# A change to a kernel

A Trainium2 kernel in raw Bass. Each change is traced through the code before it is run; then its result is given, and at the end why.

## The inputs

From the reference program:

~~~python
kernel_name = 'mk_gnn_preln_d4_gnn_r8_049a5c'
~~~

The reference program's inputs, by name, type and shape:

~~~text
x: float32 [12500, 64]
src: int32 [412500]
dst: int32 [412500]
edge_attr_32: float32 [412500, 32]
edge_type_8: int32 [412500]
edge_weight1: float32 [412500, 1]
L0_gnn_W: float32 [64, 64]
L0_gnn_b: float32 [64]
L1_gnn_u: float32 [16, 1]
L1_gnn_W1: float32 [97, 128]
L1_gnn_b1: float32 [128]
L1_gnn_W2: float32 [128, 64]
L1_gnn_b2: float32 [64]
L2_gnn_weight_r: float32 [8, 64, 64]
L3_gnn_attn_l: float32 [64]
L3_gnn_attn_r: float32 [64]
~~~

## The kernel

This version passes the check below. Parts that the changes do not touch are left out, as marked.

~~~python
import concourse.bass as bass
from concourse import mybir
from contextlib import ExitStack
P = 128
D = 64
A = 32
HID = 128
LOW = -1.7e38
F32 = mybir.dt.float32
BF16 = mybir.dt.bfloat16
I32 = mybir.dt.int32
ALU = mybir.AluOpType
ACT = mybir.ActivationFunctionType
AX = mybir.AxisListType.X
class Steps:
    def __init__(self, engine, sem):
        self.engine, self.sem, self.count = engine, sem, 0
    def done(self, instruction):
        self.count += 1
        instruction.then_inc(self.sem, 1)
        self.engine.wait_ge(self.sem, self.count)
def build(nc, x, src, dst, etype, weight, attr, W0, b0, u, W1, b1, W2, b2, Wr, attn_l, attn_r, out, L):
    J = src.shape[1]
    NCH = J // L
    EP = P * J
    N = out.shape[0]
    HT = x.shape[0] // P
    NP = HT * P
    R = Wr.shape[0]
    TG = 7
    NG = HT // TG
    HL = L // 2
    FM = D + 2
    assert NCH % 6 == 0 and HT % TG == 0 and L % 2 == 0 and NP > N
    h_table = nc.dram_tensor("h_table", [NP, D], F32, kind="Internal").ap()
    rel_table = nc.dram_tensor("rel_table", [R * NP, D], F32, kind="Internal").ap()
    att_table = nc.dram_tensor("att_table", [NP, D + 1], F32, kind="Internal").ap()
    rel_index = nc.dram_tensor("rel_index", [P, J], I32, kind="Internal").ap()
    er_table = nc.dram_tensor("er_table", [NP, 1], F32, kind="Internal").ap()
    er_start = nc.dram_tensor("er_start", [EP + NP, 1], F32, kind="Internal").ap()
    scan_wsum = nc.dram_tensor("scan_wsum", [EP + 1, D], F32, kind="Internal").ap()
    scan_pool = nc.dram_tensor("scan_pool", [EP + 1, D], F32, kind="Internal").ap()
    scan_rel = nc.dram_tensor("scan_rel", [EP + 1, D], F32, kind="Internal").ap()
    scan_att = nc.dram_tensor("scan_att", [EP + 1, FM], F32, kind="Internal").ap()
    by_src = nc.dram_tensor("by_src", [EP + 2, A + 1], F32, kind="Internal").ap()
    ctx = ExitStack()
    with ctx:
        def sb(name, shape, dt=F32, c=ctx):
            return c.enter_context(nc.sbuf_tensor(name, shape, dt))
        def ps(name, shape, dt=F32, c=ctx):
            return c.enter_context(nc.psum_tensor(name, shape, dt))
        phase_sems = []
        def semaphore(name, c=None):
            if c is None:
                return ctx.enter_context(nc.semaphore(name))
            phase_sems.append(c.enter_context(nc.semaphore(name)))
            return phase_sems[-1]
        def clear_semaphores():
            used = list(phase_sems)
            phase_sems.clear()
            with nc.Block() as block:
                @block.sync
                def _(sp):
                    for s in used:
                        sp.sem_clear(s)
        def phase(c):
            c.callback(clear_semaphores)
            return c.enter_context(nc.Block())
        X = sb("X", [P, HT, D])
        H = sb("H", [P, HT, D])
# ... lines 71 to 82 left out
        TP = 2 * TG
        NPC = HT // TP
        def tiles(a, g):
            return a[:, g * TG:(g + 1) * TG]
        def group_wide(a, g, n):
            return tiles(a, g).unsqueeze(2).to_broadcast([P, TG, n])
        class GroupNorm:
            def __init__(self, dve, st, square, s_var, s_root):
                self.dve, self.st, self.square, self.s_var, self.s_root = dve, st, square, s_var, s_root
            def centre(self, g):
                v, st, xg, hg = nc.vector, self.st, tiles(X, g), tiles(H, g)
                mean, var = tiles(stat[:, 0, :], g), tiles(stat[:, 1, :], g)
                st.done(v.tensor_reduce(mean, xg, AX, ALU.add))
                st.done(v.scalar_tensor_tensor(hg, mean.unsqueeze(2).to_broadcast([P, TG, D]), -1.0 / D, xg, ALU.mult, ALU.add))
                st.done(v.tensor_tensor(self.square[:], hg, hg, ALU.mult))
                st.done(v.tensor_reduce(var, self.square[:], AX, ALU.add))
                v.tensor_scalar(var, var, 1.0 / D, 1e-5, ALU.mult, ALU.add).then_inc(self.s_var, 1)
            def scale(self, g, into):
                root = tiles(stat[:, 2, :], g)
                self.dve.wait_ge(self.s_root, g + 1)
                self.st.done(nc.vector.reciprocal(root, root))
                return nc.vector.scalar_tensor_tensor(into, tiles(H, g), 0.0, root.unsqueeze(2).to_broadcast([P, TG, D]), ALU.max, ALU.mult)
        def group_root(act, g, s_var, s_root):
            act.wait_ge(s_var, g + 1)
            nc.scalar.activation(tiles(stat[:, 2, :], g), tiles(stat[:, 1, :], g), ACT.Sqrt).then_inc(s_root, 1)
        with ExitStack() as c:
# ... lines 109 to 113 left out
            s_types, s_index = semaphore("types_loaded", c), semaphore("index_ready", c)
            s_x = [semaphore(f"x_loaded{n}", c) for n in range(NPC)]
            s_made, s_filled, s_steps, s_var, s_root, s_h, s_table = (
                semaphore(n, c) for n in
# ... lines 118 to 120 left out
            def _(pool):
                nc.gpsimd.iota(iota_i[:], [[1, P]], base=0, channel_multiplier=0,
                               allow_small_or_imprecise_dtypes=True).then_inc(s_made, 1)
                nc.gpsimd.memset(ident[:], 1.0).then_inc(s_made, 1)
                nc.gpsimd.memset(below_b[:], 1.0).then_inc(s_made, 1)
                pool.wait_ge(s_made, 3)
                nc.gpsimd.affine_select(out=ident[:], in_=ident[:], compare_op=ALU.is_equal, fill=0.0, base=0,
                                        pattern=[[1, P]], channel_multiplier=-1).then_inc(s_made, 1)
                nc.gpsimd.affine_select(out=below_b[:], in_=below_b[:], compare_op=ALU.is_gt, fill=0.0, base=0,
                                        pattern=[[1, P]], channel_multiplier=-1).then_inc(s_made, 1)
# ... lines 131 to 149 left out
            def _(act):
                act.dma_start(types[:], etype).then_inc(s_types, 16)
                act.dma_start(sources[:], src).then_inc(s_types, 16)
                for g in range(NG):
                    group_root(act, g, s_var, s_root)
                act.wait_ge(s_index, 1)
                act.dma_start(rel_index, types[:]).then_inc(s_table, 16)
# ... lines 157 to 172 left out
        def gathered_layer(kind, table, width, rows_out, c0, c1, counts=None, pooled=False, ahead=None):
            F = FM if kind == "att" else D
            NAME = f"{kind}{c0}"
            NL = 3 if kind == "rel" else 4
            NC = c1 - c0
            SIDE = J // NC
            HG = SIDE // HL
            with ExitStack() as c:
                def slots(name, shape, dt=F32):
                    return [sb(f"{NAME}_{name}{s}", shape, dt, c) for s in range(2)]
                def sem(name):
                    return semaphore(f"{NAME}_{name}", c)
                G = ([ahead["rows"], sb(f"{NAME}_G1", [P, L, width], F32, c)] if ahead else slots("G", [P, L, width]))
                S = slots("S", [P, L, F])
                idx = slots("idx", [P, L], I32)
                keys = slots("keys", [P, L + 1], I32)
                same = slots("same", [P, L])
                loaded = [sem(f"loaded{s}") for s in range(2)]
                gathered = [ahead["gathered"] if ahead and s == 0 else semaphore(f"{NAME}_gathered{s}") for s in range(2)]
                stored = [sem(f"stored{s}") for s in range(2)]
                same_ready, scanned, issuing = sem("same_ready"), sem("scanned"), sem("issuing")
                PRIMED = 3 if kind == "att" else 2
                if kind == "wsum":
                    wt = slots("wt", [P, L])
                    weighed = sem("weighed")
                if counts:
                    by, count = counts
                    side_keys = slots("side_keys", [P, SIDE], I32)
                    parts_i = sb(f"{NAME}_parts_i", [P, 2, SIDE], I32, c)
                    parts = sb(f"{NAME}_parts", [P, 2, SIDE], BF16, c)
                    low = slots("low", [P, HL, P], BF16)
                    high = slots("high", [P, HL, HT], BF16)
                    zero_b = sb(f"{NAME}_zero_b", [P, P], BF16, c)
                    C = ps(f"{NAME}_C", [P, 512], c=c)
# ... lines 207 to 209 left out
                if pooled:
                    prow = sb("pool_row", [P, SIDE + 1, A + 1], F32, c)
                    pS = sb("pool_S", [P, SIDE, 2 * A], F32, c)
                    psame = sb("pool_same", [P, SIDE], F32, c)
                    pcut = sb("pool_cut", [P, SIDE], F32, c)
                    pstate = sb("pool_state", [P, 2 * A], F32, c)
                    prow_loaded, psame_ready, pcut_ready, pscanned, pstate_ready, pstored = (
                        sem(n) for n in ("prow_loaded", "psame_ready", "pcut_ready", "pscanned", "pstate_ready", "pstored"))
                if kind == "att":
                    er_in = slots("er_in", [P, L])
                    er = slots("er", [P, L])
                    cut = slots("cut", [P, L])
                    score = slots("score", [P, L])
                    top = slots("top", [P, L + 1])
                    held = slots("held", [P, L])
                    ex = slots("ex", [P, 2, L])
                    er_first = sb("er_first", [P, 1], F32, c)
                    key_first = sb("key_first", [P, 1], I32, c)
                    er_fetched, key_loaded = semaphore("er_fetched"), sem("key_loaded")
                    att_step, ex_ready, exped = sem("att_step"), sem("ex_ready"), sem("exped")
                block = phase(c)
                by_part = lambda flat: flat.rearrange("(p j) -> p j", p=P)
                key_cols = lambda off, at, n: by_part(dst[off:EP + off])[:, bass.ds(at, n)]
                sorted_rows = lambda off: by_src[off:EP + off, :].rearrange("(p j) f -> p j f", p=P)
                @block.sync
                def _(sp):
                    if kind == "att":
                        sp.dma_start(key_first[:], by_part(dst[1:1 + EP])[:, 0:1], allow_slow_non_contiguous=True).then_inc(key_loaded, 16)
                    with sp.Fori(0, NC // 2) as i:
                        for s in range(2):
                            at = (2 * i + (s + c0)) * L
                            sp.wait_ge(scanned, 2 * i + s + PRIMED - 1)
                            sp.dma_start(idx[s][:], (rel_index if kind == "rel" else src)[:, bass.ds(at, L)]).then_inc(loaded[s], 16)
                            sp.dma_start(keys[s][:, 0:L], key_cols(0, at, L)).then_inc(loaded[s], 16)
                            sp.dma_start(keys[s][:, L:L + 1], key_cols(1, at + L - 1, 1), allow_slow_non_contiguous=True).then_inc(loaded[s], 16)
                            if kind == "wsum":
                                sp.dma_start(wt[s][:], weight[:, bass.ds(at, L)]).then_inc(loaded[s], 16)
                            if kind == "att":
                                sp.dma_start(er_in[s][:], er_start[0:EP, :].rearrange("(p j) o -> p (j o)", p=P)[:, bass.ds(at, L)]).then_inc(loaded[s], 16)
                            side = (2 * i + s) * SIDE
                            if counts:
                                sp.wait_ge(parted, 2 * i + s + 1)
                                sp.dma_start(side_keys[s][:], src[:, bass.ds(side, SIDE)] if by == "src" else key_cols(1, side, SIDE)
                                             ).then_inc(side_loaded[s], 16)
                            if pooled:
                                sp.wait_ge(pscanned, 2 * i + s + 1)
                                sp.dma_start(prow[:, 0:SIDE, :], sorted_rows(0)[:, bass.ds(side, SIDE), :]).then_inc(prow_loaded, 16)
                                sp.dma_start(prow[:, SIDE:SIDE + 1, :], sorted_rows(1)[:, bass.ds(side + SIDE - 1, 1), :]).then_inc(prow_loaded, 16)
                @block.gpsimd
                def _(pool):
# ... lines 260 to 264 left out
                    def gather(i, s):
                        pool.wait_ge(loaded[s], 16 * NL * i + 16 * NL)
                        pool.wait_ge(scanned, 2 * i + s + PRIMED - 1)
                        pool.sem_inc(issuing, 1)
                        for j in range(L):
                            pool.indirect_dma_start(
                                out=G[s][:, j, :], out_offset=None, in_=table,
                                in_offset=bass.IndirectOffsetOnAxis(ap=idx[s][:, j:j + 1], axis=0)
                            ).then_inc(gathered[s], 16)
# ... lines 274 to 279 left out
                def _(dve):
                    v = nc.vector
                    def count_side(i, s):
                        k = 2 * i + s
                        dve.wait_ge(side_loaded[s], 16 * i + 16)
                        v.tensor_scalar(parts_i[:, 0, :], side_keys[s][:], 127, None, ALU.bitwise_and)
                        v.tensor_scalar(parts_i[:, 1, :], side_keys[s][:], 7, None, ALU.logical_shift_right).then_inc(split, 1)
                        dve.wait_ge(split, k + 1)
                        v.tensor_copy(parts[:], parts_i[:]).then_inc(parted, 1)
                        dve.wait_ge(parted, k + 3)
                        for g in range(HG):
                            n, b = 2 * HG * i + s * HG + g, (s * HG + g) % 2
# ... lines 292 to 294 left out
                            v.tensor_tensor(low[b][:], iota(P), part(0, P), ALU.is_equal)
                            v.tensor_tensor(high[b][:], iota(HT), part(1, HT), ALU.is_equal).then_inc(oh_ready, 1)
                    def pool_side(i, s):
                        k = 2 * i + s
                        dve.wait_ge(prow_loaded, 32 * k + 32)
                        v.tensor_tensor(psame[:], prow[:, 1:SIDE + 1, A], prow[:, 0:SIDE, A], ALU.is_equal).then_inc(psame_ready, 1)
                        dve.wait_ge(psame_ready, k + 1)
                        v.tensor_scalar(pcut[:], psame[:], -LOW, LOW, ALU.mult, ALU.add).then_inc(pcut_ready, 1)
                        dve.wait_ge(pcut_ready, k + 1)
                        dve.wait_ge(pstored, 16 * k + 16)
                        dve.wait_ge(pstate_ready, k + 1)
                        for f in range(2 * A):
                            top_f = f >= A
                            last = v.tensor_tensor_scan(
                                pS[:, :, f], (pcut if top_f else psame)[:], prow[:, 1:SIDE + 1, f % A], pstate[:, f:f + 1],
                                ALU.add if top_f else ALU.mult, ALU.max if top_f else ALU.add)
                        last.then_inc(pscanned, 1)
                        dve.wait_ge(pscanned, k + 2)
                        v.tensor_copy(pstate[:], pS[:, SIDE - 1, :]).then_inc(pstate_ready, 1)
                    if c0 == 0:
                        v.memset(S[1][:, L - 1, :], 0.0).then_inc(scanned, 1)
                    else:
                        v.tensor_copy(S[1][:, L - 1, :], wsum_state[:]).then_inc(scanned, 1)
                    if kind == "att":
                        v.memset(top[1][:, L:L + 1], LOW).then_inc(scanned, 1)
                        dve.wait_ge(er_fetched, 16)
                        v.tensor_copy(er[1][:, L - 1:L], er_first[:]).then_inc(scanned, 1)
                    else:
                        v.memset(S[0][:, L - 1, :], 0.0).then_inc(scanned, 1)
# ... lines 324 to 327 left out
                    if pooled:
                        v.memset(pstate[:, 0:A], 0.0)
                        v.memset(pstate[:, A:], LOW).then_inc(pstate_ready, 1)
                        dve.sem_inc(pscanned, 1)
                    with dve.Fori(0, NC // 2) as i:
                        for s in range(2):
# ... lines 334 to 336 left out
                            if pooled:
                                pool_side(i, s)
                            dve.wait_ge(loaded[s], 16 * NL * i + 16 * NL)
                            v.tensor_tensor(same[s][:], keys[s][:, 1:L + 1], keys[s][:, 0:L], ALU.is_equal).then_inc(same_ready, 1)
                            dve.wait_ge(gathered[s], 16 * L * (i + 1))
                            dve.wait_ge(stored[s], 16 * i + 16)
                            dve.wait_ge(same_ready, k + 1)
                            if kind == "wsum":
                                v.tensor_tensor(G[s][:], G[s][:], wt[s][:].unsqueeze(2).to_broadcast([P, L, D]), ALU.mult).then_inc(weighed, 1)
                                dve.wait_ge(weighed, k + 1)
                            dve.wait_ge(scanned, k + PRIMED)
                            if kind == "att":
                                v.tensor_tensor_scan(er[s][:], same[s][:], er_in[s][:], er[1 - s][:, L - 1:L], ALU.mult, ALU.add)
                                v.tensor_scalar(cut[s][:], same[s][:], -LOW, LOW, ALU.mult, ALU.add)
                                v.tensor_copy(top[s][:, 0:1], top[1 - s][:, L:L + 1]).then_inc(att_step, 1)
                                dve.wait_ge(att_step, 5 * k + 1)
                                v.tensor_tensor(held[s][:], G[s][:, :, D], er[s][:], ALU.add).then_inc(att_step, 1)
                                dve.wait_ge(att_step, 5 * k + 2)
                                v.scalar_tensor_tensor(score[s][:], held[s][:], 0.2, held[s][:], ALU.mult, ALU.max).then_inc(att_step, 1)
                                dve.wait_ge(att_step, 5 * k + 3)
                                v.tensor_tensor_scan(top[s][:, 1:L + 1], cut[s][:], score[s][:], top[s][:, 0:1], ALU.add, ALU.max).then_inc(att_step, 1)
                                dve.wait_ge(att_step, 5 * k + 4)
                                v.tensor_tensor(held[s][:], top[s][:, 0:L], cut[s][:], ALU.add).then_inc(att_step, 1)
                                dve.wait_ge(att_step, 5 * k + 5)
                                v.tensor_tensor(ex[s][:, 0, :], held[s][:], top[s][:, 1:L + 1], ALU.subtract)
                                v.tensor_tensor(ex[s][:, 1, :], score[s][:], top[s][:, 1:L + 1], ALU.subtract)
                                v.tensor_copy(S[s][:, :, D + 1], top[s][:, 1:L + 1]).then_inc(ex_ready, 1)
                                dve.wait_ge(exped, k + 1)
                                v.tensor_tensor(G[s][:, :, 0:D], G[s][:, :, 0:D], ex[s][:, 1, :].unsqueeze(2).to_broadcast([P, L, D]), ALU.mult).then_inc(ex_ready, 1)
                                dve.wait_ge(ex_ready, 2 * k + 2)
                                v.tensor_tensor_scan(S[s][:, :, D], ex[s][:, 0, :], ex[s][:, 1, :], S[1 - s][:, L - 1, D:D + 1], ALU.mult, ALU.add)
                            keep = ex[s][:, 0, :] if kind == "att" else same[s][:]
                            for f in range(D):
                                last = v.tensor_tensor_scan(S[s][:, :, f], keep, G[s][:, :, f], S[1 - s][:, L - 1, f:f + 1], ALU.mult, ALU.add)
                            last.then_inc(scanned, 1)
# ... lines 372 to 378 left out
                def _(act):
# ... lines 380 to 383 left out
                    with act.Fori(0, NC // 2) as i:
                        for s in range(2):
                            if pooled:
                                act.wait_ge(pscanned, 2 * i + s + 2)
                                act.dma_start(scan_pool[0:EP, :].rearrange("(p j) f -> p j f", p=P)[:, bass.ds((2 * i + s) * SIDE, SIDE), :],
                                              pS[:]).then_inc(pstored, 16)
                            if kind == "att":
                                act.wait_ge(ex_ready, 4 * i + 2 * s + 1)
                                nc.scalar.activation(ex[s][:], ex[s][:], ACT.Exp).then_inc(exped, 1)
                            act.wait_ge(scanned, 2 * i + s + 1 + PRIMED)
                            act.dma_start(rows_out[0:EP, :].rearrange("(p j) f -> p j f", p=P)[:, bass.ds((2 * i + (s + c0)) * L, L), :],
                                          S[s][:]).then_inc(stored[s], 16)
# ... lines 396 to 415 left out
        def places(by, count, first, end, base):
            with ExitStack() as c:
# ... lines 418 to 422 left out
                s_ones, s_sum, s_steps = (semaphore(f"{n}_{by}", c) for n in ("ones_made", "prefix_ready", "place_steps"))
# ... lines 424 to 443 left out
                def _(pe):
                    pe.wait_ge(s_ones, 1)
                    nc.tensor.matmul(within[:, 0:HT], below_b[:], count[:], start=True, stop=True)
                    nc.tensor.matmul(total[:, 0:HT], ones[:], count[:], start=True, stop=True).then_inc(s_sum, 1)
        def scatter_by_source(ahead):
            AHEAD = 4
            with ExitStack() as c:
                def slots(name, shape, dt=F32, n=2):
                    return [sb(f"sort_{name}{s}", shape, dt, c) for s in range(n)]
                def sem(name):
                    return semaphore(f"sort_{name}", c)
# ... lines 455 to 474 left out
                scattered = [semaphore(f"scattered{s}") for s in range(2)]
# ... lines 476 to 482 left out
                PIECES = 10 if L % 20 == 0 else L // 2
                PIECE, EVERY = L // PIECES, L // 2 // PIECES
                END = NCH * L
                @block.sync
                def _(sp):
                    sp.dma_start(ahead["index"][:], src[:, NCH // 3 * L:(NCH // 3 + 1) * L]).then_inc(index_loaded, 16)
                    with sp.Fori(0, NCH // 2) as i:
                        for s in range(2):
                            at = (2 * i + s) * L
                            sp.wait_ge(rows_ready, 2 * i + s + 1)
                            sp.wait_ge(parted, 2 * i + s + 1)
                            sp.dma_start(keys[s][:], src[:, bass.ds(at, L)]).then_inc(loaded[s], 16)
                            sp.dma_start(feat[s][:], attr.rearrange("(p j) f -> p j f", p=P)[:, bass.ds(at, L), :]).then_inc(loaded[s], 16)
                @block.gpsimd
                def _(pool):
                    def issue(k, s, n):
                        pool.wait_ge(rows_ready, k + 3)
                        pool.wait_ge(place_ready, k + 2)
                        pool.sem_inc(issuing, 1)
                        for j in range(L):
                            pool.indirect_dma_start(
                                out=by_src, out_offset=bass.IndirectOffsetOnAxis(ap=place_i[s][:, j:j + 1], axis=0),
                                in_=row[s][:, j, :], in_offset=None).then_inc(scattered[s], 16)
                            if j == L // 4 and n is not None:
                                pool.wait_ge(scattered[1 - s], 16 * L * n)
                                pool.sem_inc(rows_used, 1)
# ... lines 509 to 524 left out
                def _(dve):
                    v = nc.vector
                    def mask(t, q):
                        dve.wait_ge(same_low, t + AHEAD)
                        v.tensor_tensor(before[q % 4][:], pS[q % 2][:, 0:P], below_b[:], ALU.mult).then_inc(before_ready, 1)
                    def pick(t, q, s):
                        dve.wait_ge(summed, t + AHEAD)
                        dve.wait_ge(placed, t - 1 + AHEAD)
                        v.tensor_tensor_reduce(out=junk[q % 2][:], in0=pG[q % 3][:, 0:HT], in1=high[q % 6][:], scale=1.0, scalar=0.0,
                                               op0=ALU.mult, op1=ALU.add, accum_out=place[s][:, q:q + 1]).then_inc(placed, 1)
                    def hand_on(k, t, s):
                        dve.wait_ge(placed, t + 1 + AHEAD)
                        dve.wait_ge(rows_used, k + 2)
                        v.tensor_copy(place_i[s][:], place[s][:]).then_inc(place_ready, 1)
# ... lines 539 to 549 left out
                    with dve.Fori(0, NCH // 2) as i:
                        for s in range(2):
                            k = 2 * i + s
                            dve.wait_ge(loaded[s], 32 * i + 32)
                            v.tensor_scalar(parts_i[:, 0, :], keys[s][:], 127, None, ALU.bitwise_and)
                            v.tensor_scalar(parts_i[:, 1, :], keys[s][:], 7, None, ALU.logical_shift_right).then_inc(split, 1)
                            dve.wait_ge(split, k + 1)
                            v.tensor_copy(parts[:], parts_i[:]).then_inc(parted, 1)
                            dve.wait_ge(parted, k + 3)
                            for q in range(L):
                                t = k * L + q
                                dve.wait_ge(placed, t - 1 + AHEAD)
                                dve.wait_ge(counted, t - 1 + AHEAD)
                                v.tensor_scalar(low[q % 4][:], iota_b[:], parts[:, 0, q:q + 1], None, ALU.is_equal)
                                v.tensor_scalar(high[q % 6][:], iota_b[:, 0:HT], parts[:, 1, q:q + 1], None, ALU.is_equal).then_inc(onehot, 1)
                                mask(t, (q - 2) % L)
                                pick(t, (q - 4) % L, s if q >= 4 else 1 - s)
# ... lines 567 to 574 left out
                def _(act):
# ... lines 576 to 582 left out
                    def keep_counts(t, q):
                        act.wait_ge(counted, t + 1 + AHEAD)
                        a.copy(counts[(q + 1) % 2][:], pC[:, 0:HT]).then_inc(copied, 1)
                    with act.Fori(0, NCH // 2) as i:
                        for s in range(2):
                            k = 2 * i + s
                            act.wait_ge(loaded[s], 32 * i + 32)
                            for q in range(L):
                                t = k * L + q
                                act.wait_ge(turned, t + 1)
                                a.copy(lowT[q % 4][:], pT[q % 2][:, 0:P])
                                a.copy(lowTf[q % 4][:], pT[q % 2][:, 0:P]).then_inc(turned_copied, 1)
                                keep_counts(t, (q - 2) % L)
                                if q == L // 2:
# ... lines 597 to 605 left out
                def _(pe):
# ... lines 607 to 619 left out
                    def count(t, q):
                        pe.wait_ge(copied, t + AHEAD)
                        mm(pC[:, 0:HT], low[q % 4][:], high[q % 6][:], start=False, stop=False,
                           skip_group_check=True).then_inc(counted, 1)
                        pe.wait_ge(placed, t + AHEAD)
                        mm(pG[q % 3][:, 0:HT], lowTf[q % 4][:], counts[q % 2][:], start=True, stop=False, skip_group_check=True)
                    def add_before(t, q):
                        pe.wait_ge(before_ready, t + AHEAD)
                        mm(pG[q % 3][:, 0:HT], before[q % 4][:], high[q % 6][:], start=False, stop=True,
                           skip_group_check=True).then_inc(summed, 1)
                    def pairs(t, q):
                        pe.wait_ge(turned_copied, t + AHEAD)
                        mm(pS[q % 2][:, 0:P], lowT[q % 4][:], lowT[q % 4][:], start=True, stop=True).then_inc(same_low, 1)
                    with pe.Fori(0, NCH // 2) as i:
                        for s in range(2):
# ... lines 635 to 647 left out
        fetched = [[semaphore(f"fetched{way}_{n}") for n in range(NPC)] for way in range(2)]
        def fetch(pool, rows, end, V, way):
            for h in range(HT):
                pool.indirect_dma_start(out=V[:, h, :], out_offset=None, in_=rows,
                                        in_offset=bass.IndirectOffsetOnAxis(ap=end[:, h:h + 1], axis=0)).then_inc(fetched[way][h // TP], 16)
        def await_group(engine, g, way, nth):
            engine.wait_ge(fetched[way][g * TG // TP], 16 * TP * nth)
        def await_fetch(engine, way, nth):
            for piece in fetched[way]:
                engine.wait_ge(piece, 16 * TP * nth)
        class Carry:
            def __init__(self, kind, rows, F, c, pR):
# ... lines 660 to 669 left out
                self.s_keys, self.s_tail, self.s_flags, self.s_T, self.s_cinT, self.s_cinP, self.s_cin, self.s_e, self.s_exp = (
                    semaphore(f"{kind}_c_{n}", c) for n in
                    ("keys", "tail", "flags", "turned", "cinT", "cin_turned", "cin", "expo", "exped"))
            def load(self, sp):
                if self.kind == "pool":
                    col = lambda off, at: by_src[off:EP + off, A:A + 1].rearrange("(p j) o -> p (j o)", p=P)[:, at:at + 1]
                else:
                    col = lambda off, at: dst[off:EP + off].rearrange("(p j) -> p j", p=P)[:, at:at + 1]
                for n, (off, at) in enumerate(((1, 0), (0, 0), (1, J - 1), (2, J - 1))):
                    sp.dma_start(self.edge_keys[:, n:n + 1], col(off, at), allow_slow_non_contiguous=True).then_inc(self.s_keys, 16)
                sp.dma_start(self.tail[:], self.rows[0:EP, :].rearrange("(p j) f -> p j f", p=P)[:, J - 1, :]).then_inc(self.s_tail, 16)
            def vector(self, dve, st):
# ... lines 682 to 709 left out
                if kind == "att":
# ... lines 711 to 720 left out
                    st.done(v.tensor_scalar(tmp[:], tmp[:], 0.0, None, ALU.min))
                    v.tensor_tensor(d1[:, 1:P], m1, mc[:, 1:P], ALU.subtract).then_inc(self.s_e, 1)
                    dve.wait_ge(self.s_e, 1)
                    v.tensor_scalar(d1[:], d1[:], 0.0, None, ALU.min).then_inc(self.s_e, 1)
# ... lines 725 to 731 left out
                if kind == "pool":
# ... lines 733 to 737 left out
                    st.done(v.tensor_scalar(tmp[A:F, 1:P], d0[A:F, 1:P], -LOW, LOW, ALU.mult, ALU.add))
                    v.tensor_tensor_scan(cinT[A:F, :], tmp[A:F, :], mc[A:F, :], LOW, ALU.add, ALU.max).then_inc(self.s_cinT, 1)
                else:
                    v.tensor_tensor_scan(cinT[:], d0[:], d1[:], 0.0, ALU.mult, ALU.add).then_inc(self.s_cinT, 1)
# ... lines 742 to 748 left out
            def scalar(self, act):
                act.wait_ge(self.s_e, 2)
                nc.scalar.activation(self.tmp[:], self.tmp[:], ACT.Exp)
                nc.scalar.activation(self.d1[:, 1:P], self.d1[:, 1:P], ACT.Exp).then_inc(self.s_exp, 1)
            def tensor(self, pe):
                mm, F, pR, fl, tail = nc.tensor.matmul, self.F, self.pR, self.fl, self.tail
# ... lines 755 to 759 left out
                mm(pR[1][0:F, P:2 * P], fl[:, 1:2].to_broadcast([P, F]), ident[:], start=True, stop=True)
                mm(pR[1][0:F, 0:P], fl[:, 0:1].to_broadcast([P, F]), ident[:], start=True, stop=True).then_inc(self.s_T, 1)
                pe.wait_ge(self.s_cinT, 1)
                if self.kind == "att":
# ... lines 764 to 766 left out
            def select(self, g, sel, iota_g):
                return nc.vector.tensor_scalar(sel[g % 2][:], iota_g[:], self.fk[:, g:g + 1], None, ALU.is_equal)
            def hand(self, g, sel, pK):
                for t in range(TG):
                    last = nc.tensor.matmul(pK[:, t * (self.F + 1):(t + 1) * (self.F + 1)], sel[g % 2][:, t * P:(t + 1) * P],
                                            self.cin[:], start=True, stop=True)
                return last
            def view(self, pK):
                return pK[:, 0:TG * (self.F + 1)].rearrange("p (t f) -> p t f", t=TG)
        def first_layers():
            with ExitStack() as c:
                V, VP = sb("V_wsum", [P, HT, D], c=c), sb("V_pool", [P, HT, D], c=c)
# ... lines 779 to 790 left out
                VT = sb("VT", [3 * A + 1, TG * P], c=c)
# ... lines 792 to 799 left out
                (s_w, s_iota, s_wt, s_wT, s_steps, s_sel, s_K, s_rows, s_turned, s_VT, s_hidP, s_hid, s_out, s_added,
                 s_var, s_root, s_h, s_hturned, s_HT, s_prod, s_made) = (
                    semaphore(f"fl_{n}", c) for n in
                    ("weights", "iota", "w_turned", "wT", "steps", "sel", "K", "rows", "turned", "VT", "hidP", "hid", "out",
                     "added", "var", "root", "h", "h_turned", "HT", "prod", "made"))
                s_stored = [semaphore(f"fl_stored{s}", c) for s in range(2)]
# ... lines 806 to 808 left out
                NW = 16 * 8
# ... lines 810 to 826 left out
                def _(pool):
                    nc.gpsimd.iota(iota_g[:], [[1, TG * P]], base=0, channel_multiplier=0,
                                   allow_small_or_imprecise_dtypes=True).then_inc(s_iota, 1)
                    fetch(pool, scan_pool, end_src, VP, 1)
                    fetch(pool, scan_wsum, end_dst, V, 0)
                    await_fetch(pool, 1, 1)
                    await_fetch(pool, 0, 1)
# ... lines 834 to 851 left out
                    def add_out(n):
                        dve.wait_ge(s_out, n + 1)
                        xg = tiles(X, n % NG)
                        v.tensor_tensor(xg, xg, out_view, ALU.add).then_inc(s_added, 1)
                        dve.wait_ge(s_added, n + 1)
# ... lines 857 to 888 left out
                    def copy_turned(n, F):
                        act.wait_ge(s_turned, n + 1)
                        a.copy(VT[0:F, :], pV[0:F, 0:TG * P]).then_inc(s_VT, 1)
# ... lines 892 to 922 left out
                    def hand(n):
                        pe.wait_ge(s_sel, n + 1)
                        (pooled if n < NG else wsum).hand(n % NG, sel, pK).then_inc(s_K, 1)
                    def turn(rows, F):
                        for t in range(TG):
                            last = nc.tensor.transpose(pV[0:F, t * P:(t + 1) * P], rows[:, t, 0:F], ident[:])
                        return last
                    def project(n, left, w):
                        if n > 0:
                            pe.wait_ge(s_added, n)
                        for t in range(TG):
                            last = mm(pO[:, t * D:(t + 1) * D], left[:, t * P:(t + 1) * P], w[:], start=True, stop=True)
                        last.then_inc(s_out, 1)
                    def relations(n, t0, t1):
                        for t in range(t0, t1):
                            k = TG * n + t
                            if k >= 2:
                                pe.wait_ge(s_made, k - 1)
                            mm(pW[k % 2][:], HTt[n % 2][:, t * P:(t + 1) * P], wr[:].rearrange("d r f -> d (r f)"),
                               start=True, stop=True).then_inc(s_prod, 1)
# ... lines 943 to 974 left out
        def relation_update():
            with ExitStack() as c:
                V = sb("V_rel", [P, HT, D], c=c)
# ... lines 978 to 987 left out
                s_w, s_node, s_steps, s_sel, s_K, s_rows, s_var, s_root, s_table, s_er, s_stored = (
                    semaphore(f"ru_{n}", c) for n in
                    ("weights", "node", "steps", "sel", "K", "rows", "var", "root", "table", "er", "stored"))
                s_spread = semaphore("er_spread")
# ... lines 992 to 994 left out
                def _(sp):
                    carry.load(sp)
                    sp.dma_start(al[:], attn_l.unsqueeze(0).to_broadcast([P, D])).then_inc(s_w, 16)
                    sp.dma_start(ar[:], attn_r.unsqueeze(0).to_broadcast([P, D])).then_inc(s_w, 16)
                    for n in range(NPC):
                        sp.wait_ge(s_table, 2 * n + 2)
                        sp.dma_start(att_table.rearrange("(h p) d -> p h d", p=P)[:, n * TP:(n + 1) * TP, :],
                                     zt[:, n * TP:(n + 1) * TP, :]).then_inc(s_stored, 16)
                    sp.dma_start(er_table.rearrange("(h p) o -> p (h o)", p=P), er[:], allow_slow_non_contiguous=True).then_inc(s_stored, 16)
                    sp.wait_ge(s_stored, 16 * NPC + 16)
# ... lines 1005 to 1064 left out
                def _(act):
                    for g in range(NG):
                        group_root(act, g, s_var, s_root)
                @block.tensor
                def _(pe):
                    carry.tensor(pe)
                    for g in range(NG):
                        pe.wait_ge(s_sel, g + 1)
                        if g >= 2:
                            pe.wait_ge(s_rows, g - 1)
                        carry.hand(g, sel, pK[g % 2]).then_inc(s_K, 1)
        def attention_update():
            with ExitStack() as c:
                V = sb("V_att", [P, HT, FM], c=c)
                ea = [sb(f"ea{s}", [P, 2, TG], c=c) for s in range(2)]
                neg = [sb(f"neg{s}", [P, TG, D], c=c) for s in range(2)]
                KW = sb("carried_weighed", [P, TG, D + 1], c=c)
# ... lines 1082 to 1085 left out
                s_iota, s_steps, s_sel, s_K, s_taken, s_e, s_exp, s_m, s_em, s_x, s_out = (
                    semaphore(f"au_{n}", c) for n in
# ... lines 1088 to 1092 left out
                def _(pool):
                    nc.gpsimd.iota(iota_g[:], [[1, TG * P]], base=0, channel_multiplier=0,
                                   allow_small_or_imprecise_dtypes=True).then_inc(s_iota, 1)
                    fetch(pool, scan_att, end_dst, V, 1)
                    await_fetch(pool, 1, 2)
# ... lines 1098 to 1140 left out
                def _(act):
                    carry.scalar(act)
                    for n in range(NG + 1):
                        if n < NG:
                            act.wait_ge(s_e, n + 1)
                            nc.scalar.activation(ea[n % 2][:], ea[n % 2][:], ACT.Exp).then_inc(s_exp, 1)
                        if n >= 1:
                            act.wait_ge(s_m, n)
                            nc.scalar.activation(neg[(n - 1) % 2][:], neg[(n - 1) % 2][:], ACT.Exp).then_inc(s_em, 1)
                @block.tensor
                def _(pe):
                    carry.tensor(pe)
                    for g in range(NG):
                        pe.wait_ge(s_sel, g + 1)
                        if g >= 2:
                            pe.wait_ge(s_taken, g - 1)
                        carry.hand(g, sel, pK[g % 2]).then_inc(s_K, 1)
# ... lines 1158 to 1173 left out
        with ExitStack() as c:
            ahead = dict(rows=sb("ahead_rows", [P, L, D], c=c), index=sb("ahead_index", [P, L], I32, c),
                         gathered=semaphore("ahead_gathered"))
# ... lines 1177 to 1184 left out
def kernel(x, src, dst, edge_attr_32, edge_type_8, edge_weight1, L0_gnn_W, L0_gnn_b, L1_gnn_u, L1_gnn_W1, L1_gnn_b1,
# ... lines 1186 to 1189 left out
    L = 60
# ... lines 1191 to 1195 left out
    ins = {k: nc.dram_tensor(f"in_{k}", v.shape, mybir.dt.from_np(v.dtype), kind="ExternalInput").ap() for k, v in arrays.items()}
    out = nc.dram_tensor("out", [n, D], F32, kind="ExternalOutput").ap()
# ... lines 1198 to 1200 left out
def layout(np, L, x, src, dst, attr, etype, weight):
    n, e = x.shape[0], src.shape[0]
    rows = -(-(n + 1) // (14 * P)) * 14 * P
    J = 6 * L * -(-e // (6 * L * P))
    ep = P * J
    def padded(a, shape, fill, at=0):
        b = np.full(shape, fill, a.dtype)
        b[at:at + a.shape[0]] = a
        return b
    x, src, dst, attr, etype, weight = (np.asarray(a) for a in (x, src, dst, attr, etype, weight))
    keys = padded(dst, (ep + 2,), n, 1)
# ... lines 1212 to 1217 left out
~~~

## The check

Each version is built for the chip and then run in the instruction-level simulator with its race detector on. The run must end, and the outputs must be finite and agree with the reference within bounds. A version can fail by a data race, a semaphore race, a deadlock, NaN or inf, wrong values, a read of memory that it has not written, or a refusal by the build. The simulator fills memory that was never written with NaN and refuses most reads of bytes that still belong to an earlier tile.

## Change 1, to the kernel above

~~~diff
--- before.py
+++ after.py
@@ -186,7 +186,8 @@
                 S = slots("S", [P, L, F])
                 idx = slots("idx", [P, L], I32)
                 keys = slots("keys", [P, L + 1], I32)
-                same = slots("same", [P, L])
+                near = ps(f"{NAME}_near", [P, 512], c=c)
+                same = [near[:, k * L:(k + 1) * L] for k in range(2)]
                 loaded = [sem(f"loaded{s}") for s in range(2)]
                 gathered = [ahead["gathered"] if ahead and s == 0 else semaphore(f"{NAME}_gathered{s}") for s in range(2)]
                 stored = [sem(f"stored{s}") for s in range(2)]
@@ -194,12 +195,13 @@
                 PRIMED = 3 if kind == "att" else 2
                 if kind == "wsum":
                     wt = slots("wt", [P, L])
-                    weighed = sem("weighed")
+                    wt_near = [near[:, (2 + k) * L:(3 + k) * L] for k in range(2)]
+                    weighed, wt_near_ready = sem("weighed"), sem("wt_near_ready")
                 if counts:
                     by, count = counts
                     side_keys = slots("side_keys", [P, SIDE], I32)
                     parts_i = sb(f"{NAME}_parts_i", [P, 2, SIDE], I32, c)
-                    parts = sb(f"{NAME}_parts", [P, 2, SIDE], BF16, c)
+                    parts = ps(f"{NAME}_parts", [P, 512], c=c)[:, 0:2 * SIDE].rearrange("p (m j) -> p m j", m=2)
                     low = slots("low", [P, HL, P], BF16)
                     high = slots("high", [P, HL, HT], BF16)
                     zero_b = sb(f"{NAME}_zero_b", [P, P], BF16, c)
@@ -210,23 +212,26 @@
                 if pooled:
                     prow = sb("pool_row", [P, SIDE + 1, A + 1], F32, c)
                     pS = sb("pool_S", [P, SIDE, 2 * A], F32, c)
-                    psame = sb("pool_same", [P, SIDE], F32, c)
-                    pcut = sb("pool_cut", [P, SIDE], F32, c)
+                    pnear = ps("pool_near", [P, 512], c=c)
+                    psame, pcut = pnear[:, 0:SIDE], pnear[:, SIDE:2 * SIDE]
                     pstate = sb("pool_state", [P, 2 * A], F32, c)
                     prow_loaded, psame_ready, pcut_ready, pscanned, pstate_ready, pstored = (
                         sem(n) for n in ("prow_loaded", "psame_ready", "pcut_ready", "pscanned", "pstate_ready", "pstored"))
                 if kind == "att":
                     er_in = slots("er_in", [P, L])
-                    er = slots("er", [P, L])
-                    cut = slots("cut", [P, L])
+                    near2 = ps("att_near2", [P, 512], c=c)
+                    er = [near[:, (2 + k) * L:(3 + k) * L] for k in range(2)]
+                    cut = [near[:, (4 + k) * L:(5 + k) * L] for k in range(2)]
                     score = slots("score", [P, L])
                     top = slots("top", [P, L + 1])
-                    held = slots("held", [P, L])
+                    first_held = slots("first_held", [P, L])
+                    held = [near2[:, k * L:(k + 1) * L] for k in range(2)]
                     ex = slots("ex", [P, 2, L])
+                    ex_near = [near2[:, (2 + 2 * k) * L:(4 + 2 * k) * L].rearrange("p (m j) -> p m j", m=2) for k in range(2)]
                     er_first = sb("er_first", [P, 1], F32, c)
                     key_first = sb("key_first", [P, 1], I32, c)
                     er_fetched, key_loaded = semaphore("er_fetched"), sem("key_loaded")
-                    att_step, ex_ready, exped = sem("att_step"), sem("ex_ready"), sem("exped")
+                    att_step, ex_ready, exped, ex_near_ready = sem("att_step"), sem("ex_ready"), sem("exped"), sem("ex_near_ready")
                 block = phase(c)
                 by_part = lambda flat: flat.rearrange("(p j) -> p j", p=P)
                 key_cols = lambda off, at, n: by_part(dst[off:EP + off])[:, bass.ds(at, n)]
@@ -285,7 +290,7 @@
                         v.tensor_scalar(parts_i[:, 0, :], side_keys[s][:], 127, None, ALU.bitwise_and)
                         v.tensor_scalar(parts_i[:, 1, :], side_keys[s][:], 7, None, ALU.logical_shift_right).then_inc(split, 1)
                         dve.wait_ge(split, k + 1)
-                        v.tensor_copy(parts[:], parts_i[:]).then_inc(parted, 1)
+                        v.tensor_copy(parts, parts_i[:]).then_inc(parted, 1)
                         dve.wait_ge(parted, k + 3)
                         for g in range(HG):
                             n, b = 2 * HG * i + s * HG + g, (s * HG + g) % 2
@@ -297,16 +302,16 @@
                     def pool_side(i, s):
                         k = 2 * i + s
                         dve.wait_ge(prow_loaded, 32 * k + 32)
-                        v.tensor_tensor(psame[:], prow[:, 1:SIDE + 1, A], prow[:, 0:SIDE, A], ALU.is_equal).then_inc(psame_ready, 1)
+                        v.tensor_tensor(psame, prow[:, 1:SIDE + 1, A], prow[:, 0:SIDE, A], ALU.is_equal).then_inc(psame_ready, 1)
                         dve.wait_ge(psame_ready, k + 1)
-                        v.tensor_scalar(pcut[:], psame[:], -LOW, LOW, ALU.mult, ALU.add).then_inc(pcut_ready, 1)
+                        v.tensor_scalar(pcut, psame, -LOW, LOW, ALU.mult, ALU.add).then_inc(pcut_ready, 1)
                         dve.wait_ge(pcut_ready, k + 1)
                         dve.wait_ge(pstored, 16 * k + 16)
                         dve.wait_ge(pstate_ready, k + 1)
                         for f in range(2 * A):
                             top_f = f >= A
                             last = v.tensor_tensor_scan(
-                                pS[:, :, f], (pcut if top_f else psame)[:], prow[:, 1:SIDE + 1, f % A], pstate[:, f:f + 1],
+                                pS[:, :, f], pcut if top_f else psame, prow[:, 1:SIDE + 1, f % A], pstate[:, f:f + 1],
                                 ALU.add if top_f else ALU.mult, ALU.max if top_f else ALU.add)
                         last.then_inc(pscanned, 1)
                         dve.wait_ge(pscanned, k + 2)
@@ -337,35 +342,39 @@
                             if pooled:
                                 pool_side(i, s)
                             dve.wait_ge(loaded[s], 16 * NL * i + 16 * NL)
-                            v.tensor_tensor(same[s][:], keys[s][:, 1:L + 1], keys[s][:, 0:L], ALU.is_equal).then_inc(same_ready, 1)
+                            v.tensor_tensor(same[s], keys[s][:, 1:L + 1], keys[s][:, 0:L], ALU.is_equal).then_inc(same_ready, 1)
                             dve.wait_ge(gathered[s], 16 * L * (i + 1))
                             dve.wait_ge(stored[s], 16 * i + 16)
                             dve.wait_ge(same_ready, k + 1)
                             if kind == "wsum":
-                                v.tensor_tensor(G[s][:], G[s][:], wt[s][:].unsqueeze(2).to_broadcast([P, L, D]), ALU.mult).then_inc(weighed, 1)
+                                v.tensor_copy(wt_near[s], wt[s][:]).then_inc(wt_near_ready, 1)
+                                dve.wait_ge(wt_near_ready, k + 1)
+                                v.tensor_tensor(G[s][:], G[s][:], wt_near[s].unsqueeze(2).to_broadcast([P, L, D]), ALU.mult).then_inc(weighed, 1)
                                 dve.wait_ge(weighed, k + 1)
                             dve.wait_ge(scanned, k + PRIMED)
                             if kind == "att":
-                                v.tensor_tensor_scan(er[s][:], same[s][:], er_in[s][:], er[1 - s][:, L - 1:L], ALU.mult, ALU.add)
-                                v.tensor_scalar(cut[s][:], same[s][:], -LOW, LOW, ALU.mult, ALU.add)
+                                v.tensor_tensor_scan(er[s], same[s], er_in[s][:], er[1 - s][:, L - 1:L], ALU.mult, ALU.add)
+                                v.tensor_scalar(cut[s], same[s], -LOW, LOW, ALU.mult, ALU.add)
                                 v.tensor_copy(top[s][:, 0:1], top[1 - s][:, L:L + 1]).then_inc(att_step, 1)
                                 dve.wait_ge(att_step, 5 * k + 1)
-                                v.tensor_tensor(held[s][:], G[s][:, :, D], er[s][:], ALU.add).then_inc(att_step, 1)
+                                v.tensor_tensor(first_held[s][:], G[s][:, :, D], er[s], ALU.add).then_inc(att_step, 1)
                                 dve.wait_ge(att_step, 5 * k + 2)
-                                v.scalar_tensor_tensor(score[s][:], held[s][:], 0.2, held[s][:], ALU.mult, ALU.max).then_inc(att_step, 1)
+                                v.scalar_tensor_tensor(score[s][:], first_held[s][:], 0.2, first_held[s][:], ALU.mult, ALU.max).then_inc(att_step, 1)
                                 dve.wait_ge(att_step, 5 * k + 3)
-                                v.tensor_tensor_scan(top[s][:, 1:L + 1], cut[s][:], score[s][:], top[s][:, 0:1], ALU.add, ALU.max).then_inc(att_step, 1)
+                                v.tensor_tensor_scan(top[s][:, 1:L + 1], cut[s], score[s][:], top[s][:, 0:1], ALU.add, ALU.max).then_inc(att_step, 1)
                                 dve.wait_ge(att_step, 5 * k + 4)
-                                v.tensor_tensor(held[s][:], top[s][:, 0:L], cut[s][:], ALU.add).then_inc(att_step, 1)
+                                v.tensor_tensor(held[s], top[s][:, 0:L], cut[s], ALU.add).then_inc(att_step, 1)
                                 dve.wait_ge(att_step, 5 * k + 5)
-                                v.tensor_tensor(ex[s][:, 0, :], held[s][:], top[s][:, 1:L + 1], ALU.subtract)
+                                v.tensor_tensor(ex[s][:, 0, :], held[s], top[s][:, 1:L + 1], ALU.subtract)
                                 v.tensor_tensor(ex[s][:, 1, :], score[s][:], top[s][:, 1:L + 1], ALU.subtract)
                                 v.tensor_copy(S[s][:, :, D + 1], top[s][:, 1:L + 1]).then_inc(ex_ready, 1)
                                 dve.wait_ge(exped, k + 1)
-                                v.tensor_tensor(G[s][:, :, 0:D], G[s][:, :, 0:D], ex[s][:, 1, :].unsqueeze(2).to_broadcast([P, L, D]), ALU.mult).then_inc(ex_ready, 1)
+                                v.tensor_copy(ex_near[s], ex[s][:]).then_inc(ex_near_ready, 1)
+                                dve.wait_ge(ex_near_ready, k + 1)
+                                v.tensor_tensor(G[s][:, :, 0:D], G[s][:, :, 0:D], ex_near[s][:, 1, :].unsqueeze(2).to_broadcast([P, L, D]), ALU.mult).then_inc(ex_ready, 1)
                                 dve.wait_ge(ex_ready, 2 * k + 2)
-                                v.tensor_tensor_scan(S[s][:, :, D], ex[s][:, 0, :], ex[s][:, 1, :], S[1 - s][:, L - 1, D:D + 1], ALU.mult, ALU.add)
-                            keep = ex[s][:, 0, :] if kind == "att" else same[s][:]
+                                v.tensor_tensor_scan(S[s][:, :, D], ex_near[s][:, 0, :], ex[s][:, 1, :], S[1 - s][:, L - 1, D:D + 1], ALU.mult, ALU.add)
+                            keep = ex_near[s][:, 0, :] if kind == "att" else same[s]
                             for f in range(D):
                                 last = v.tensor_tensor_scan(S[s][:, :, f], keep, G[s][:, :, f], S[1 - s][:, L - 1, f:f + 1], ALU.mult, ALU.add)
                             last.then_inc(scanned, 1)
~~~

### Trace

1. The diff, in order.
- `same` becomes two 60-column views of a PSUM tensor `near` [P, 512].
- wsum gains `wt_near`, `near` columns 120-239, and semaphore `wt_near_ready`.
- `parts` goes from BF16 SBUF to an fp32 PSUM view `[P, 2, SIDE]`.
- `psame` and `pcut` become halves of `pnear` in PSUM.
- att: `er` and `cut` move to `near`; `held` and a new `ex_near` to `near2`; `first_held` is new in SBUF; semaphore `ex_near_ready` is new.
- Uses in `count_side`, `pool_side` and the main DVE loop follow; two `tensor_copy` instructions with waits are added.

2. Shapes and overlap. L = 60. `near`: `same` 0-59 and 60-119; `er` 120-179, 180-239; `cut` 240-299, 300-359. `wt_near` uses 120-239, but only under wsum, where `er` does not exist. `near2`: `held` 0-59, 60-119; `ex_near[0]` is (2·60):(4·60) = 120-239, `ex_near[1]` is 240-359. All are below 512 and disjoint. For SIDE = J/NC with J = NCH·60: NC = NCH gives 60, two thirds gives 90, one third gives 180. `parts` and `pnear` then need at most 2·180 = 360 columns. Each tensor is 512 fp32 = 2048 bytes, exactly one bank.

3. Bank total. A counted, pooled wsum layer holds `near`, `parts`, `C`, `pnear`: four. A counted att layer would hold `near`, `near2`, `parts`, `C`: four. The PSUM tensors of the other phases sit in their own `ExitStack` where printed. Lines 71-82 and 207-209 are unseen; no ninth bank is visible.

4. Does a VectorE instruction take two tensor inputs from PSUM? The Trainium skill (PSUM page) says the second would read as zeros, pointer scalars excepted. The main ones:
- `er` scan: `same[s]` PSUM, `er_in` SBUF, initial `er[1-s]` a [P,1] pointer.
- `cut`: one input.
- `first_held`: `G` SBUF, `er` PSUM.
- `score`: `first_held` twice, SBUF. This explains the split name: the old `held` in PSUM would have been read twice.
- `top` scan: `cut` PSUM, `score` SBUF.
- `held`: `top` SBUF, `cut` PSUM.
- `ex[:,0]`: `held` PSUM, `top` SBUF.
- G multiply: G SBUF, `ex_near` PSUM.
- scan into `S[:, :, D]`: `ex_near` PSUM, `ex[s][:,1,:]` SBUF, initial SBUF.
- feature scans: `keep` PSUM, `G` SBUF.
- pool scans: `pcut` or `psame` PSUM, `prow` SBUF.
- wsum multiply: G SBUF, `wt_near` PSUM.
None has two. The one-hot comparisons read `part(...)`, whose definition is in lines 292-294, left out; the same `iota_b` style operand would be SBUF.

5. Write dtypes. Every PSUM output is fp32: `same`, `er`, `cut`, `held`, `ex_near`, `wt_near`, `psame`, `pcut`, and `parts`, converted from I32. Values in `parts` are at most 127 or a small quotient, exact in fp32, so equality with the iota is unchanged. Four-byte writes meet the PSUM rule.

6. Does another engine touch the new banks? GpSimd and DMA cannot reach PSUM. Printed DMAs of this layer that load tiles write `idx`, `keys`, `wt`, `er_in`, `side_keys`, `prow`, `key_first` and `G`, all still SBUF. ACT runs `activation(ex[s][:], ex[s][:], ACT.Exp)` on the SBUF `ex`, and its stores read `pS` and `S[s]`, SBUF. PE reads `low`/`high` and writes `C`, a separate bank. Only VectorE uses `near`, `near2`, `pnear` and `parts`, so the printed lines offer no pair of engines for a bank collision.

7. Added copy in wsum. Writer of `wt[s]`: the SP DMA, counted in `loaded[s]`, NL = 4, so trip i waits 64·i + 64, before the copy. Copy increments `wt_near_ready`; wait k + 1: k = 0 needs 1, k = 1 needs 2, k = NC-1 needs NC; one increment each. The multiply follows that wait. Overwrite of `wt_near[0]` at k = 2: the multiply of k = 0 was covered by `wait_ge(weighed, 1)`. Reload of `wt[0]` for k = 2 waits `scanned` ≥ 3, meaning the k = 0 scans after two primings, later than the copy. Ordered.

8. Added copy in att. `ex_ready` is raised to 2k+1, ACT exponentiates both rows, `exped` reaches k+1, VectorE waits on it, copies `ex` to `ex_near`, then waits `ex_near_ready` ≥ k+1. For k = 0, 1, last: 1, 2, NC. ACT waits for `4i+2s+1`: 1, 3, 5, which is unchanged. The next writes to `ex[0]` come at k = 2, after `scanned` ≥ k + 3 = 5, so the k = 0 and k = 1 scans have finished. `ex_near[0]` is rewritten behind that same wait.

9. `held` and `first_held`. Step counts stay 5 per trip: top copy, `first_held`, `score`, `top` scan, `held`. Each consumer waits for its producer: `score` waits 5k+2, `ex` waits 5k+5. Nothing reads `held` before its write.

10. First reads and recurrences. At k = 0 the `er` scan reads `er[1][:, 59:60]`, written by `v.tensor_copy(er[1][:, L - 1:L], er_first[:])` with a `scanned` increment that `wait_ge(scanned, 3)` covers. At k = 1 it reads `er[0]` column 59 from trip 0, behind the next wait. `same[0]` rewritten at k = 2 follows trip 1's wait for trip 0's scans. `psame`: the rewrite at k+1 follows `wait_ge(pscanned, k + 2)`, as does `pcut`. `parts` is rewritten after the one-hots that read it; the gating of unseen lines 292-294 is not altered.

11. Names and clears. `{NAME}_near` differs by kind and c0. `att_near2` stands with `er_fetched`, and `pool_near` with `pool_row`, fixed names of single-use branches. The new semaphores use `sem`, so they enter `phase_sems`; the clear runs after the block exits, because `c.callback` is registered before the block is entered.

12. Weighing. No fault follows from the printed lines. The riskiest new access is the scan reading `ex_near[s][:, 0, :]` beside `ex[s][:, 1, :]`: `dve.wait_ge(ex_near_ready, k + 1)` orders it, and keeping the second operand in SBUF makes it legal. Residual risk is the hidden `part` lines and hidden PSUM allocation. The forecast is a pass.

Verdict before the run: it passes the check (chance of passing: 86 in 100).

### Result

The version passed the check. It also gave the right result on a Trainium2 chip.

## Why change 1 passed

A near version failed with a data race:

~~~text
PsumBankConflict: PSUM bank conflict (core 0): DVE WRITE(wsum0_near) and the earlier Activation WRITE(wsum0_near) both use PSUM bank 0, partitions 0-31, and nothing orders them: the earlier instruction is Activation instruction #18 and engine DVE is only synchronized with Activation instructions through #17.
Prior Instruction I-1092 : ACT TensorCopy wait:S[wsum0_weighed]>=R[Activation_tmp_1089] out=[dt.float32@wsum0_near_set+120:[[512, 128], [1, 60]]] in=[dt.float32@wsum0_wt0_set:[[60, 128], [1, 60]]]  update:S[wsum0_wt_ready]++1
[cut]
~~~

From that version to this one (the hunks that bear on the fault; 3 others are left out):

~~~diff
--- before.py
+++ after.py
@@ -348,5 +348,6 @@
                             dve.wait_ge(same_ready, k + 1)
                             if kind == "wsum":
-                                dve.wait_ge(wt_ready, k + 1)
+                                v.tensor_copy(wt_near[s], wt[s][:]).then_inc(wt_near_ready, 1)
+                                dve.wait_ge(wt_near_ready, k + 1)
                                 v.tensor_tensor(G[s][:], G[s][:], wt_near[s].unsqueeze(2).to_broadcast([P, L, D]), ALU.mult).then_inc(weighed, 1)
                                 dve.wait_ge(weighed, k + 1)
@@ -394,14 +397,6 @@
                                 act.dma_start(scan_pool[0:EP, :].rearrange("(p j) f -> p j f", p=P)[:, bass.ds((2 * i + s) * SIDE, SIDE), :],
                                               pS[:]).then_inc(pstored, 16)
-                            if kind == "wsum":
-                                act.wait_ge(loaded[s], 16 * NL * i + 16 * NL)
-                                if s == 0:
-                                    act.wait_ge(weighed, 2 * i)
-                                else:
-                                    act.wait_ge(weighed, 2 * i)
-                                nc.scalar.copy(wt_near[s], wt[s][:]).then_inc(wt_ready, 1)
                             if kind == "att":
                                 act.wait_ge(ex_ready, 4 * i + 2 * s + 1)
-                                nc.scalar.activation(ex_near[s], ex[s][:], ACT.Exp)
                                 nc.scalar.activation(ex[s][:], ex[s][:], ACT.Exp).then_inc(exped, 1)
                             act.wait_ge(scanned, 2 * i + s + 1 + PRIMED)
~~~

The move most easily broken is the copy of the weights into PSUM. `near` is one bank: `same[s]` takes columns 0-119 and `wt_near[s]` columns 120-239. In the near version ACT filled `wt_near` with `nc.scalar.copy(wt_near[s], wt[s][:])`, behind waits on `loaded[s]` and `weighed`, neither of which orders it against the same side's `is_equal` on DVE. The message shows that write, at `wsum0_near_set+120`, and a DVE write to `wsum0_near` in bank 0, with DVE synchronized only through Activation #17 and the copy being #18. The DVE write is likely the `is_equal` into `same[s]`, which stands before `dve.wait_ge(wt_ready, k + 1)`. The columns are disjoint, but that does not help: the message forbids unordered use of one bank by two engines, and the Trainium skill's PSUM page states the same rule per bank and 32-partition quadrant.

The passing version issues `v.tensor_copy(wt_near[s], wt[s][:]).then_inc(wt_near_ready, 1)` on DVE, and ACT's `ACT.Exp` into `ex_near[s]` is gone too. In the printed lines DVE is then the only engine on `near`, `near2`, `pnear` and `parts`. `dve.wait_ge(wt_near_ready, k + 1)` orders the copy before the multiply. No instruction whose operands are printed in full reads two tensors from PSUM: `score` reads `first_held[s]` from SBUF.

The trace in hindsight. The forecast was right. Step 6 decided it: ACT touches only SBUF in the printed lines of `gathered_layer`, so the new banks have one engine. Step 4 closed the second risk, two PSUM tensor inputs, and step 7 the order of the weight copy.



Step 12 called the `ex_near[s][:, 0, :]` scan the riskiest access; the near version's run points instead at the engine that fills `wt_near`, which steps 6 and 7 had covered. Steps 3, 4, 10 and 11 leaned partly on left-out lines: the other PSUM tensors, the definition of `part`, the gating of the one-hots, and how often the fixed-name branches are called. The pass settles these doubts for the simulator, and the separate chip run gave the right result.

To carry over. When small operands are packed into one PSUM bank, list every engine that writes or reads any column of that bank. If a second engine fills one of them, order it against all of the first engine's accesses to the bank, not only against the reader of those columns.
